# A change to a kernel

A Trainium2 kernel in raw Bass. Each change is traced through the code before it is run; then its result is given, and at the end why.

## The inputs

From the reference program:

~~~python
kernel_name = 'mk_decoder_preln_d1_seqx_r4_f5f559'
~~~

The reference program's inputs, by name, type and shape:

~~~text
x: float32 [4, 512, 512]
ctx_2048: float32 [4, 512, 512]
L0_attn_Wq: float32 [512, 2048]
L0_attn_bq: float32 [2048]
L0_attn_Wk: float32 [512, 2048]
L0_attn_bk: float32 [2048]
L0_attn_Wv: float32 [512, 2048]
L0_attn_bv: float32 [2048]
L0_attn_Wo: float32 [2048, 512]
L0_attn_bo: float32 [512]
L0_xattn_gamma: float32 []
L0_ffn_w1: float32 [1365, 512]
L0_ffn_w3: float32 [1365, 512]
L0_ffn_w2: float32 [512, 1365]
~~~

## The kernel

This version passes the check below. Parts that the changes do not touch are left out, as marked.

~~~python
from collections import namedtuple
from contextlib import ExitStack
import concourse.bass as bass
from concourse import mybir
F32 = mybir.dt.float32
F32R = mybir.dt.float32r
I32 = mybir.dt.int32
ACT = mybir.ActivationFunctionType
ALU = mybir.AluOpType
AX = mybir.AxisListType.X
P = 128
B, T, C = 4, 512, 512
CK = C // P
TJ = T // P
# ... lines 15 to 22 left out
HID = int(2 * C * 4 / 3)
HC = -(-HID // P)
HP = HC * P
# ... lines 26 to 86 left out
def decoder_block(nc, x, ctx, wk, wq, wo, wvt, bk, bq, bv_col, bo, gamma, w1t, w3t, w2t, out):
    x1_dram = nc.dram_tensor("x1_scratch", [B, T, C], F32, kind="Internal").ap()
    stat_dram = nc.dram_tensor("stat_scratch", [B, T, 2], F32, kind="Internal").ap()
# ... lines 90 to 94 left out
    with stack:
# ... lines 96 to 98 left out
        for name in (
# ... lines 100 to 107 left out
            "x1d_in0", "x1d_in1", "kd_in0", "kd_in1", "vd_in", "gam_in", "w_in", "w2_in", "x2_in", "x2_kept", "r_half", "u0_ready", "u1_ready", "u0_free", "u1_free", "gh2", "gl2", "y_ready", "st_in", "xq", "qh", "ql", "kh", "kl", "vth",
            "s_ready", "s_free", "t_ready", "t_free", "r_ready", "r_free",
            "xmx", "xrinv", "xpn", "pxh", "x3n", "x3h", "link_b",
# ... lines 111 to 113 left out
        ident = stack.enter_context(nc.sbuf_tensor("ident", [P, P], F32))
# ... lines 115 to 126 left out
        bank = [stack.enter_context(nc.psum_tensor(f"bank{i}", [P, 512], F32)) for i in range(8)]
        CREDIT = {"dve": ("y", "u0_free", "u1_free"), "pool": ("gl2",), "sp": ("y_out",)}
# ... lines 129 to 150 left out
        KB = 1024
# ... lines 152 to 185 left out
        w13 = put("w13", 0, [P, 2, CK, HID], F32R)
        vd, th = put("vd", 43 * KB, [P, C]), put("th", 45 * KB, [P, T])
# ... lines 188 to 194 left out
        x3h, x3l = put("x3h", 112 * KB, [P, CK, T], F32R), put("x3l", 120 * KB, [P, CK, T], F32R)
        kl = put("kl", 128 * KB, [P, 2, C], F32R)
        uu, gf = put("uu", 132 * KB, [P, T]), put("gf", 134 * KB, [P, T])
        gth, gtl = put("gth", 136 * KB, [P, HC, T], F32R), put("gtl", 158 * KB, [P, HC, T], F32R)
        w2 = put("w2", 180 * KB, [P, HC, C], F32R)
        mem.close()
        u_bank, y_bank = bank[5:7], [bank[7], bank[5]]
        main = Mem(x1d=x1d, kd=kd, vd=vd, qst=qst, kh=kh, kl=kl, vts=vts, pe_x=pe_x, pxh=pxh, pxl=pxl, x2=x2,
                   s=bank[0:2], t=bank[2:4], r=bank[4], ring=2)
# ... lines 204 to 237 left out
        U_PIECES = 2 * HC
# ... lines 239 to 243 left out
        def t_x3(b, t):
            return b * T_TILES + (V_TILES + 4 * XH + t)
# ... lines 246 to 251 left out
        def x3_bank(b, t):
            return bank[4 + t % 2] if b == 0 else main.t[t_x3(0, t) % 2]
# ... lines 254 to 259 left out
        def sp_head(sp, m, b, h):
# ... lines 261 to 268 left out
            for half in range(2):
                part = slice(XD * half, XD * (half + 1))
# ... lines 271 to 297 left out
        def sp_w2(sp):
            sp.wait_ge(s["out_ready"], PASSES * GROUPS * PB * HG)
            for b in range(B - PB, B):
                sp.wait_ge(s[f"x1_out{b}"], 16)
            full = HC - 1
            sp.dma_start(w2[:, 0:full, :].bitcast(F32), wq_dram[2][0:full * P, :].rearrange("(c p) n -> p c n", p=P)).then_inc(s["w2_in"], 16)
            sp.dma_start(w2[0:chunk_rows(full), full, :].bitcast(F32), wq_dram[2][full * P:HID, :]).then_inc(s["w2_in"], 16)
        def sp_w13(sp, w):
            if w == 0:
                sp.wait_ge(s["a_ready"], A["M", PASSES - 1, GROUPS - 1, CK - 1, PB - 1] + 1)
                for v in range(3):
                    sp.wait_ge(s[f"w_stored{v}"], 16 * (TERNARY // 3))
            else:
                sp.wait_ge(s["wal_pool"], wal_pool(PASSES, 0))
                sp.wait_ge(s["wbl"], CK * load(PASSES, 0))
            sp.dma_start(w13[:, w].bitcast(F32), wq_dram[w].rearrange("(c p) n -> p c n", p=P)).then_inc(s["w_in"], 16)
        def stage_b_sp(sp):
            p = PASSES - 1
            sp_w13(sp, 1)
            sp_x2_back(sp)
            sp.wait_ge(s["a_ready"], A["R", p, GROUPS - 1, CK - 1, 1] + 1)
            sp_stats(sp, 1)
            sp_head(sp, main, 1, 0)
            sp_head(sp, main, 1, 1)
            sp_x1_data(sp, p, 0)
            sp_x1_stat(sp, p, 0)
            sp_x1_data(sp, p, 1)
            sp_head(sp, main, 1, 2)
            sp_w2(sp)
            sp_x1_stat(sp, p, 1)
            sp.wait_ge(s["x2_kept"], TJ)
            sp.dma_start(main.x2[:], x1_dram[1].rearrange("(t p) c -> p t c", p=P)).then_inc(s["x2_in"], 16)
            for h in range(3, XH):
                sp_head(sp, main, 1, h)
            for b in range(2, B):
                sp_rows(sp, b, b - 2)
            sp_rows(sp, None, B - 2)
            sp_rows(sp, None, B - 1)
            sp.wait_ge(s["y_out"], 1 + 16 * TJ * B)
            sp.wait_ge(s["gate_dve"], B)
            sp.wait_ge(s["gate_pool"], B * S_TILES)
            sp.wait_ge(s["gate_sp"], 1)
        def pe_vt(pe, m, b, h):
            pe.wait_ge(s["vd_in"], b * 16 * V_TILES + 16 * (h // 2 + 1))
            pe_wait(pe, "t_free", t_v(b, h), m.ring)
            tb = m.t[t_v(0, h) % 2]
            for c in range(CK):
                mm = pe.transpose(tb[:, c * P:(c + 1) * P], m.vd[:, c * P:(c + 1) * P], ident[:])
            mm.then_inc(s["t_ready"], 1)
        def pe_wait(pe, free, index, ring):
            if index >= ring:
                pe.wait_ge(s[free], index - (ring - 1))
        def pe_pt(pe, m, b, h, q):
            pe.wait_ge(s["xpn"], b * S_TILES + (4 * h + q + 1))
            pe_wait(pe, "t_free", t_p(b, h, q), m.ring)
            tb = m.t[t_p(0, h, q) % 2]
            for c in range(CK):
                mm = pe.transpose(tb[:, c * P:(c + 1) * P], m.pe_x[:, q, c * P:(c + 1) * P], ident[:])
            mm.then_inc(s["t_ready"], 1)
        def pe_sx(pe, m, b, h, q):
            if q == 0:
                pe.wait_ge(s["ql"], b * XH + (h + 1))
                pe.wait_ge(s["kl"], b * XH + (h + 1))
            pe_wait(pe, "s_free", b * S_TILES + (4 * h + q), m.ring)
            lhs = m.qst[:, h % 2, q * P:(q + 1) * P]
            pe.matmul(m.s[q % 2][:], lhs, m.kh[:, h % 2, :], start=True, stop=False)
            pe.matmul(m.s[q % 2][:], lhs, m.kl[:, h % 2, :], start=False, stop=True).then_inc(s["s_ready"], 1)
        def pe_ret(pe, m, b, h, half):
            n = b * XH + h
            pe.wait_ge(s["t_free"], t_p(b, h, 2 * half + 1) + 1)
            if half == 0:
                pe_wait(pe, "r_free", n, 1)
            cols = slice(2 * P * half, 2 * P * (half + 1))
            for c in range(CK):
                lhs = m.vts[:, h % 4, c, :]
                pe.matmul(m.r[:, cols], lhs, m.pxh[:, c, cols], start=c == 0, stop=False)
                mm = pe.matmul(m.r[:, cols], lhs, m.pxl[:, c, cols], start=False, stop=c == CK - 1)
            mm.then_inc(s["r_ready"], 1)
        def pe_up(pe, f, piece):
            i, w = piece // 2, piece % 2
            m = chunk_rows(i)
# ... lines 379 to 405 stand in the diff
            tb = x3_bank(b, t)
            for c in range(CK):
                mm = pe.transpose(tb[:, c * P:(c + 1) * P], pe_x[:, t, c * P:(c + 1) * P], ident[:])
            mm.then_inc(s["t_ready"], 1)
        def pe_turn(pe, b, f, nxt):
            for h in range(XH):
# ... lines 412 to 418 stand in the diff
                        if q == 1 and h >= 2:
                            pe_ret(pe, main, b, h - 2, 1)
                        if q == 3 and h >= 1:
                            pe_ret(pe, main, b, h - 1, 0)
# ... lines 423 to 442 stand in the diff
            if f is not None:
                pe_down(pe, f, TJ - 1)
            if b is not None:
                for t in range(2, TJ):
                    pe_x3(pe, b, t)
        def stage_b_pe(pe):
            turns(lambda b, f, nxt: pe_turn(pe, b, f, nxt))
        def act_prep(act, m, b, h):
            n, slot = b * XH + h, h % 2
            act.wait_ge(s[f"kd_in{slot}"], b * 128 + 32 * (h // 2 + 1))
            if h >= 2 or b > 0:
                act.wait_ge(s["s_ready"], b * S_TILES + 4 * (h - 1))
            act.activation(m.kh[:, slot, :], m.kd[:, slot, :], ACT.Copy).then_inc(s["kh"], 1)
            act.wait_ge(s["xq"], n + 1)
            act.activation(m.qst[:, slot, :], m.x1d[:, slot, :], ACT.Copy).then_inc(s["qh"], 1)
        def v_tile(m, h):
            tb = m.t[t_v(0, h) % 2][:].rearrange("p (c e n) -> p e c n", e=2, n=XD)
            return tb, m.vts[:, h % 4:h % 4 + 2, :, 0:XD], m.vts[:, h % 4:h % 4 + 2, :, XD:P]
        def act_vt(act, m, b, h):
            tb, high, low = v_tile(m, h)
            act.wait_ge(s["t_ready"], t_v(b, h) + 1)
            act.activation(high, tb, ACT.Copy).then_inc(s["vth"], 1)
        def act_px(act, m, b, h, q):
            tb = m.t[t_p(0, h, q) % 2][:].rearrange("p (c n) -> p c n", n=P)
            act.wait_ge(s["t_ready"], t_p(b, h, q) + 1)
            act.activation(m.pxh[:, :, q * P:(q + 1) * P], tb, ACT.Copy).then_inc(s["pxh"], 1)
        def act_exp(act, m, b, h, q):
            act.wait_ge(s["xmx"], b * S_TILES + (4 * h + q + 1))
            act.activation(m.pe_x[:, q, :], m.s[q % 2][:], ACT.Exp, bias=xmx[:, q:q + 1],
                           accum_out=xrs[:, q:q + 1]).then_inc(s["s_free"], 1)
        def act_tanh(act, f, piece):
            i, w = piece // 2, piece % 2
            m = chunk_rows(i)
            n = f * HC + i
            if w == 0:
                act.wait_ge(s["u0_ready"], n + 1)
                act.wait_ge(s["u0_free"], 1 + n)
                act.activation(th[0:m, :], u_bank[0][0:m, :], ACT.Tanh, scale=wthr[0:m, 0, 0:1]).then_inc(s["tanh"], 1)
        def act_gate(act, f, piece):
            i, w = piece // 2, piece % 2
            m = chunk_rows(i)
            if w:
                act.wait_ge(s["u1_free"], 1 + f * HC + i + 1)
                act.activation(gth[0:m, i, :], gf[0:m, :], ACT.Copy).then_inc(s["gh2"], 1)
        def act_keep(act, f, t):
            act.wait_ge(s["x3n"], (f + 1) * TJ)
            act.wait_ge(s["y_out"], 1 + f * (16 * TJ))
            act.activation(x2res[:, t, :], x2[:, t, :], ACT.Copy).then_inc(s["x2_kept"], 1)
        def act_x3(act, b, t):
            tb = x3_bank(b, t)[:].rearrange("p (c n) -> p c n", n=P)
            act.wait_ge(s["t_ready"], t_x3(b, t) + 1)
            act.activation(x3h[:, :, t * P:(t + 1) * P], tb, ACT.Copy).then_inc(s["x3h"], 1)
        def act_turn(act, b, f, nxt):
            for n in range(S_TILES):
                h, q = n // 4, n % 4
                if f is not None:
# ... lines 499 to 509 stand in the diff
                    if n < TJ:
                        act_keep(act, f, n)
                    for piece in pieces(n - GATE_LAG):
                        act_gate(act, f, piece)
            if f is not None:
                for n in range(S_TILES, S_TILES + GATE_LAG):
                    for piece in pieces(n - TANH_LAG):
                        act_tanh(act, f, piece)
                    for piece in pieces(n - GATE_LAG):
                        act_gate(act, f, piece)
            if b is not None:
                for q in range(4):
                    act_px(act, main, b, XH - 1, q)
                if nxt is not None:
                    act_prep(act, main, nxt, 0)
                for t in range(TJ):
                    act_x3(act, b, t)
        def stage_b_act(act):
            turns(lambda b, f, nxt: act_turn(act, b, f, nxt))
        def dve_q(dve, m, b, h):
            n, slot = b * XH + h, h % 2
            dve.wait_ge(s[f"x1d_in{slot}"], b * 128 + 32 * (h // 2 + 1))
            if h == 0:
                dve.wait_ge(s["st_in"], b * 32 + 32)
            dve.tensor_scalar(m.x1d[:, slot, :], m.x1d[:, slot, :], stx[:, h, 0:1], stx[:, h, 1:2],
                              ALU.subtract, ALU.mult).then_inc(s["xq"], 1)
        def dve_vt(dve, m, b, h):
            tb, high, low = v_tile(m, h)
            dve.wait_ge(s["vth"], b * V_TILES + (h // 2 + 1))
            dve.tensor_tensor(low, tb, high.bitcast(F32), ALU.subtract).then_inc(s["t_free"], 1)
        def dve_px(dve, m, b, h, q):
            tb = m.t[t_p(0, h, q) % 2][:].rearrange("p (c n) -> p c n", n=P)
            dve.wait_ge(s["pxh"], b * S_TILES + (4 * h + q + 1))
            dve.tensor_tensor(m.pxl[:, :, q * P:(q + 1) * P], tb, m.pxh[:, :, q * P:(q + 1) * P].bitcast(F32),
                              ALU.subtract).then_inc(s["t_free"], 1)
        def dve_max(dve, m, b, h, q):
            dve.wait_ge(s["s_ready"], b * S_TILES + (4 * h + q + 1))
            dve.reduce_max(xmx[:, q:q + 1], m.s[q % 2][:], axis=AX, negate=True).then_inc(s["xmx"], 1)
        def dve_rinv(dve, m, b, h, q):
            dve.wait_ge(s["s_free"], b * S_TILES + (4 * h + q + 1))
            dve.reciprocal(xri[:, q:q + 1], xrs[:, q:q + 1]).then_inc(s["xrinv"], 1)
        def dve_ret(dve, m, b, h):
            n = b * XH + h
            rows_ = slice(XD * (h % 2), XD * (h % 2) + XD)
            dve.wait_ge(s["r_ready"], 2 * n + 2)
            dst = m.x2[rows_, h // 2, :]
            if h == 0:
                dve.wait_ge(s["x2_in"], b * 16 + 16)
            dve.tensor_tensor(dst, dst, m.r[0:XD, :], ALU.add).then_inc(s["r_half"], 1)
            dve.wait_ge(s["r_half"], n + 1)
            dve.tensor_tensor(dst, dst, m.r[XD:P, :], ALU.add).then_inc(s["r_free"], 1)
        def dve_moments(dve, m, b, t):
            dve.wait_ge(s["r_free"], b * XH + 2 * (t + 1))
            dve.bn_stats(bst_b[:, t, :], m.x2[:, t, :])
        def dve_up(dve, f, piece):
            i, w = piece // 2, piece % 2
            m = chunk_rows(i)
            n = f * HC + i
            if w == 0:
                dve.wait_ge(s["tanh"], n + 1)
                dve.wait_ge(s["u1_free"], 1 + n)
                dve.scalar_tensor_tensor(uu[0:m, :], th[0:m, :], 1.0, u_bank[0][0:m, :], ALU.add, ALU.mult).then_inc(s["u0_free"], 1)
            else:
                dve.wait_ge(s["u1_ready"], n + 1)
                dve.wait_ge(s["u0_free"], 1 + n + 1)
                dve.wait_ge(s["gl2"], 1 + n)
                dve.scalar_tensor_tensor(gf[0:m, :], uu[0:m, :], wscale[0:m, 0:1], u_bank[1][0:m, :], ALU.mult, ALU.mult).then_inc(s["u1_free"], 1)
        def dve_y(dve, f, t):
            dve.wait_ge(s["y_ready"], f * TJ + (t + 1))
            if t == 0:
                dve.wait_ge(s["x2_kept"], f * TJ + TJ)
            dve.scalar_tensor_tensor(x2res[:, t, :], y_bank[t % 2][:], wmean[:, 2:3], x2res[:, t, :],
                                     ALU.mult, ALU.add).then_inc(s["y"], 1)
        def dve_moments_back(dve, t):
            dve.wait_ge(s["x2_back"], 16)
            dve.bn_stats(bst_b[:, t, :], x2[:, t, :])
        def dve_x3(dve, b, count):
            def link(ins):
                count[0] += 1
                ins.then_inc(s["link_b"], 1)
                dve.wait_ge(s["link_b"], b * LINK_B + count[0])
            dve.wait_ge(s["r_free"], b * XH + XH)
            i = dve.bn_stats(bst_b[:, TJ - 1, :], x2[:, TJ - 1, :])
            link(i)
            gate(dve, "dve")
            for t in range(TJ):
                i = dve.bn_aggr(mv_b[:, t, :], bst_b[:, t, :])
            link(i)
            link(dve.tensor_copy(nvar_b[:], mv_b[:, :, 1]))
            newton_rsqrt(dve, link, rstd_b[:], ntmp_b[:], nvar_b[:])
            assert count[0] == LINK_B, count
        def dve_x3n(dve, b, t):
            dve.wait_ge(s["t_ready"], t_x3(b, 0))
            dve.tensor_scalar(pe_x[:, t, :], x2[:, t, :], mv_b[:, t, 0:1], rstd_b[:, t:t + 1], ALU.subtract, ALU.mult).then_inc(s["x3n"], 1)
        def dve_x3l(dve, b, t):
            tb = x3_bank(b, t)[:].rearrange("p (c n) -> p c n", n=P)
            dve.wait_ge(s["x3h"], b * TJ + (t + 1))
            dve.tensor_tensor(x3l[:, :, t * P:(t + 1) * P], tb, x3h[:, :, t * P:(t + 1) * P].bitcast(F32),
                              ALU.subtract).then_inc(s["t_free"], 1)
        def dve_turn(dve, b, f, nxt, between=None):
            for n in range(S_TILES):
                h, q = n // 4, n % 4
                if b is not None:
# ... lines 613 to 619 stand in the diff
                        dve_up(dve, f, piece)
                if b is not None:
                    if h:
# ... lines 623 to 631 stand in the diff
            if f is not None:
                for n in range(S_TILES, S_TILES + TANH_LAG):
                    for piece in pieces(n - TANH_LAG):
                        dve_up(dve, f, piece)
            if b is not None:
                dve_rinv(dve, main, b, XH - 1, 3)
                dve_px(dve, main, b, XH - 1, 0)
                dve_ret(dve, main, b, XH - 2)
                dve_px(dve, main, b, XH - 1, 1)
                dve_px(dve, main, b, XH - 1, 2)
                dve_moments(dve, main, b, TJ - 2)
                if nxt is not None:
                    dve_q(dve, main, nxt, 0)
            if f is not None:
                dve_y(dve, f, 0)
            if b is not None:
                dve_px(dve, main, b, XH - 1, 3)
                dve_ret(dve, main, b, XH - 1)
                dve_x3(dve, b, [0])
                for t in range(TJ):
                    dve_x3n(dve, b, t)
            if f is not None:
                for t in range(1, TJ - 1):
                    dve_y(dve, f, t)
            if b is not None:
                dve_x3l(dve, b, 0)
                dve_x3l(dve, b, 1)
            if f is not None:
                dve_y(dve, f, TJ - 1)
            if b is not None:
                for t in range(2, TJ):
                    dve_x3l(dve, b, t)
        def stage_b_dve(dve, link):
            def attention_rest(n):
                if n < 4:
                    dve_x1(dve, link, PASSES - 1, 1, n)
            turns(lambda b, f, nxt: dve_turn(dve, b, f, nxt, attention_rest if f == 0 else None))
        def pool_prep(pool, m, b, h):
            n, slot = b * XH + h, h % 2
            pool.wait_ge(s["kh"], n + 1)
            pool.tensor_tensor(m.kl[:, slot, :], m.kd[:, slot, :], m.kh[:, slot, :].bitcast(F32), ALU.subtract).then_inc(s["kl"], 1)
            pool.wait_ge(s["qh"], n + 1)
            pool.wait_ge(s["kl"], n + 1)
            pool.tensor_tensor(m.qst[XD:P, slot, :], m.x1d[XD:P, slot, :], m.qst[XD:P, slot, :].bitcast(F32), ALU.subtract).then_inc(s["ql"], 1)
            pool.wait_ge(s["ql"], n + 1)
        def pool_prob(pool, m, b, h, q):
            pool.wait_ge(s["xrinv"], b * S_TILES + (4 * h + q + 1))
            gate(pool, "pool")
            pool.tensor_scalar(m.pe_x[:, q, :], m.pe_x[:, q, :], xri[:, q:q + 1], gam[:], ALU.mult, ALU.mult).then_inc(s["xpn"], 1)
        def pool_up(pool, f, piece):
            i, w = piece // 2, piece % 2
            if w:
                m = chunk_rows(i)
                pool.wait_ge(s["gh2"], f * HC + (i + 1))
                pool.tensor_tensor(gtl[0:m, i, :], gf[0:m, :], gth[0:m, i, :].bitcast(F32), ALU.subtract).then_inc(s["gl2"], 1)
        def pool_turn(pool, b, f, nxt):
            for n in range(S_TILES):
                h, q = n // 4, n % 4
                if b is not None:
                    if n:
                        pool_prob(pool, main, b, (n - 1) // 4, (n - 1) % 4)
                    if q == 0 and h + 1 < XH:
                        pool_prep(pool, main, b, h + 1)
                if f is not None:
                    for piece in pieces(n - GATE_LAG):
                        pool_up(pool, f, piece)
            if b is not None:
                pool_prob(pool, main, b, XH - 1, 3)
            if f is not None:
                for n in range(S_TILES, S_TILES + GATE_LAG):
                    for piece in pieces(n - GATE_LAG):
                        pool_up(pool, f, piece)
            if nxt is not None:
                pool_prep(pool, main, nxt, 0)
        def stage_b_pool(pool):
            turns(lambda b, f, nxt: pool_turn(pool, b, f, nxt))
        def halves(ap):
            v = ap.rearrange("(p j) c -> p j c", j=TJ)
            return v[:, 0:2], v[:, 2:4]
        def sp_rows_in(sp, p, i):
# ... lines 712 to 870 left out
        def pe_gram(pe, p, i):
            for c in range(CK):
                u = A["G", p, i, c]
                pe_bank(pe, u)
                for j in range(TJ):
# ... lines 876 to 880 left out
                    mm = three_passes(pe, a_bank(u)[:], ph[:, i, j, c * P:(c + 1) * P], pl[:, i, j, c * P:(c + 1) * P],
                                      ph[:, i, j, :], pl[:, i, j, :], j == 0, j == TJ - 1)
                mm.then_inc(s["a_ready"], 1)
        def pe_m_tile(pe, p, g, c, i, ks):
# ... lines 885 to 889 left out
            for k in ks:
                if c == 0 and i == 0:
                    wait_a(pe, p, g, k)
                mm = three_passes(pe, a_bank(u)[:], gh[i][:, k, c * P:(c + 1) * P], gl[i][:, k, c * P:(c + 1) * P],
                                  wah[:, k, :], wal[:, k, :], k == 0, k == CK - 1)
            if CK - 1 in ks:
                mm.then_inc(s["a_ready"], 1)
# ... lines 897 to 899 left out
        def pe_s(pe, p, g, c):
            pe.wait_ge(s["a_free"], A["M", p, g, c, PB - 1] + 1)
            pe.wait_ge(s["wbl"], CK * load(p, g) + c + 1)
            for pr in range(2):
# ... lines 904 to 906 left out
                for h in range(2):
                    col = (2 * pr + h) * P
                    mm = three_passes(pe, pair_bank(pr)[:, 256 * h:256 * (h + 1)],
# ... lines 910 to 912 left out
                if c == CK - 1:
                    mm.then_inc(s["s_done"], 1)
        def pe_t(pe, p, g):
            for pr in range(2):
# ... lines 917 to 920 left out
                elif p:
                    pe.wait_ge(s["t_free"], t_p(0, XH - 1, 3) + 1)
                if n >= 2:
                    pe.wait_ge(s["att_free"], n - 1)
                for q in range(4):
                    mm = pe.transpose(late_bank(pr)[:, q * P:(q + 1) * P], pw[:, pr, q * P:(q + 1) * P], ident[:])
                mm.then_inc(s["att_ready"], 1)
        def pe_t_early(pe, g, pr, before):
            p = PASSES - 1
            pe.wait_ge(s["s_read"], pair(p, g, pr) + 1)
            pe.wait_ge(s["t_free"], before)
            for q in range(4):
                mm = pe.transpose(early.t[0][:, q * P:(q + 1) * P], pw[:, pr, q * P:(q + 1) * P], ident[:])
            mm.then_inc(s["att_ready"], 1)
        def pe_early_scores(pe, n):
# ... lines 936 to 939 left out
            if n == 0:
                pe_vt(pe, early, 0, 0)
            elif n % 8 == 7 and h + 1 < XH:
                pe_vt(pe, early, 0, h + 1)
# ... lines 944 to 995 left out
        def pe_y_tile(pe, p, j, i, c, ts):
# ... lines 997 to 999 left out
            for t in ts:
                if c == 0 and i == 0:
                    wait_a(pe, p, GROUPS + j, t)
                mm = three_passes(pe, a_bank(u)[:], ph[:, i, t, c * P:(c + 1) * P], pl[:, i, t, c * P:(c + 1) * P],
                                  wah[:, t, :], wal[:, t, :], t == 0, t == TJ - 1)
            if TJ - 1 in ts:
                mm.then_inc(s["a_ready"], 1)
# ... lines 1007 to 1028 left out
        def pe_r(pe, p, j):
            pe.wait_ge(s["ptl"], GROUPS * p + j + 1)
            pe.wait_ge(s["wbl"], CK * load(p, GROUPS + j + 1))
            for c in range(CK):
                for hp in range(2):
                    u = A["R", p, j, c, hp]
                    pe_bank(pe, u)
                    for h in range(2):
                        col = slice(256 * h, 256 * (h + 1))
                        head, rows_ = 2 * hp + h, slice(c * P, (c + 1) * P)
                        mm = three_passes(pe, a_bank(u)[:, col], wbh[:, head, rows_], wbl[:, head, rows_],
                                          pth[:, hp, col], ptl[:, hp, col], True, True)
                    mm.then_inc(s["a_ready"], 1)
        def pe_out(pe, p, j, i, a):
# ... lines 1043 to 1050 left out
            for c in range(CK):
                mm = three_passes(pe, late_bank(n)[:], rh[:, c, a // 2, q:q + P], rl[:, c, a // 2, q:q + P],
                                  yh[:, i, c, :], yl[:, i, c, :], c == 0, c == CK - 1)
            mm.then_inc(s["out_ready"], 1)
# ... lines 1055 to 1171 left out
        def act_early_step(act, n):
            h, q = divmod(n, 4)
            if n == 0:
                act_vt(act, early, 0, 0)
            elif n % 8 == 7 and h + 1 < XH:
                act_vt(act, early, 0, h + 1)
# ... lines 1178 to 1365 left out
        def dve_early_values(dve, n):
            h, q = divmod(n, 4)
            if n == 0:
                dve_vt(dve, early, 0, 0)
            elif n % 8 == 7 and h + 1 < XH:
                dve_vt(dve, early, 0, h + 1)
# ... lines 1372 to 1625 left out
def kernel(x, ctx_2048, L0_attn_Wq, L0_attn_bq, L0_attn_Wk, L0_attn_bk, L0_attn_Wv, L0_attn_bv, L0_attn_Wo, L0_attn_bo,
# ... lines 1627 to 1635 left out
    arrays = {
        "x": x, "ctx": ctx_2048,
        "wk": by_group(L0_attn_Wk), "wq": by_group(L0_attn_Wq),
        "wo": np.asarray(L0_attn_Wo).reshape(GROUPS, P, TJ, D).transpose(0, 2, 1, 3).reshape(GROUPS, T, D),
# ... lines 1640 to 1643 left out
        "w1t": np.asarray(L0_ffn_w1).T, "w3t": np.asarray(L0_ffn_w3).T, "w2t": np.asarray(L0_ffn_w2).T,
# ... lines 1645 to 1648 left out
    out = nc.dram_tensor("out_0", (B, T, C), F32, kind="ExternalOutput").ap()
# ... lines 1650 to 1652 left out
~~~

## The check

Each version is built for the chip and then run in the instruction-level simulator with its race detector on. The run must end, and the outputs must be finite and agree with the reference within bounds. A version can fail by a data race, a semaphore race, a deadlock, NaN or inf, wrong values, a read of memory that it has not written, or a refusal by the build. The simulator fills memory that was never written with NaN and refuses most reads of bytes that still belong to an earlier tile.

## Change 1, to the kernel above

~~~diff
--- before.py
+++ after.py
@@ -379,27 +379,31 @@
             if piece == 0:
                 pe.wait_ge(s["w_in"], 32)
                 pe.wait_ge(s["out_free"], PASSES * GROUPS * PB * HG)
-                pe.wait_ge(s["t_free"], t_x3(f, TJ))
                 pe.wait_ge(s["y"], 1 + f * TJ)
             pe.wait_ge(s[f"u{w}_free"], 1 + f * HC + i)
-            for c in range(CK):
-                lhs = w13[:, w, c, i * P:i * P + m]
-                pe.matmul(u_bank[w][0:m, :], lhs, x3h[:, c, :], start=c == 0, stop=False)
-                mm = pe.matmul(u_bank[w][0:m, :], lhs, x3l[:, c, :], start=False, stop=c == CK - 1)
+            for cols in (slice(0, T // 2), slice(T // 2, T)) if piece == 0 else (slice(0, T),):
+                if piece == 0:
+                    pe.wait_ge(s["t_free"], t_x3(f, cols.stop // P))
+                for c in range(CK):
+                    lhs = w13[:, w, c, i * P:i * P + m]
+                    pe.matmul(u_bank[w][0:m, cols], lhs, x3h[:, c, cols], start=c == 0, stop=False)
+                    mm = pe.matmul(u_bank[w][0:m, cols], lhs, x3l[:, c, cols], start=False, stop=c == CK - 1)
             mm.then_inc(s[f"u{w}_ready"], 1)
-        def pe_down(pe, f, t):
-            pe.wait_ge(s["gl2"], 1 + f * HC + HC)
-            if t == 0:
+        def pe_down(pe, f, t, chunks=range(HC)):
+            if 0 in chunks and t == 0:
                 pe.wait_ge(s["w2_in"], 32)
-            if t >= 2:
+            if 0 in chunks and t >= 2:
                 pe.wait_ge(s["y"], 1 + f * TJ + (t - 1))
-            if t == 1:
+            if 0 in chunks and t == 1:
                 pe.wait_ge(s["u0_free"], 1 + f * HC + HC)
-            for i in range(HC):
+            for i in chunks:
                 k = chunk_rows(i)
+                if t == 0:
+                    pe.wait_ge(s["gl2"], 1 + f * HC + i + 1)
                 pe.matmul(y_bank[t % 2][:], gth[0:k, i, t * P:(t + 1) * P], w2[0:k, i, :], start=i == 0, stop=False)
                 mm = pe.matmul(y_bank[t % 2][:], gtl[0:k, i, t * P:(t + 1) * P], w2[0:k, i, :], start=False, stop=i == HC - 1)
-            mm.then_inc(s["y_ready"], 1)
+            if HC - 1 in chunks:
+                mm.then_inc(s["y_ready"], 1)
         def pe_x3(pe, b, t):
             pe.wait_ge(s["x3n"], b * TJ + (t + 1))
             pe_wait(pe, "t_free", t_x3(b, t), 2)
@@ -412,7 +416,7 @@
                 for q in range(4):
                     if b is not None:
                         pe_sx(pe, main, b, h, q)
-                        if q == 0 and h % 2 == 0:
+                        if q == 0 and h % 2 == 0 and h:
                             pe_vt(pe, main, b, h)
                         if h:
                             pe_pt(pe, main, b, h - 1, q)
@@ -423,20 +427,28 @@
                     if f is not None:
                         for piece in pieces(4 * h + q):
                             pe_up(pe, f, piece)
+                    if b is not None and h == 0 and q == 1:
+                        pe_vt(pe, main, b, 0)
             if b is not None:
                 pe_pt(pe, main, b, XH - 1, 0)
                 pe_ret(pe, main, b, XH - 2, 1)
                 pe_pt(pe, main, b, XH - 1, 1)
+            if f is not None:
+                pe_down(pe, f, 0, range(0, HC // 2))
+            if b is not None:
                 pe_pt(pe, main, b, XH - 1, 2)
             if f is not None:
-                pe_down(pe, f, 0)
+                pe_down(pe, f, 0, range(HC // 2, HC))
             if b is not None:
                 pe_pt(pe, main, b, XH - 1, 3)
                 pe_ret(pe, main, b, XH - 1, 0)
+            if f is not None:
+                pe_down(pe, f, 1, range(0, 3))
+            if b is not None:
                 pe_ret(pe, main, b, XH - 1, 1)
             if f is not None:
-                for t in range(1, TJ - 1):
-                    pe_down(pe, f, t)
+                pe_down(pe, f, 1, range(3, HC))
+                pe_down(pe, f, 2)
             if b is not None:
                 pe_x3(pe, b, 0)
                 pe_x3(pe, b, 1)
@@ -499,11 +511,13 @@
                     for piece in pieces(n - TANH_LAG):
                         act_tanh(act, f, piece)
                 if b is not None:
-                    if q == 0 and h % 2 == 0:
+                    if q == 0 and h % 2 == 0 and h:
                         act_vt(act, main, b, h)
                     if h:
                         act_px(act, main, b, h - 1, q)
                     act_exp(act, main, b, h, q)
+                    if h == 0 and q == 1:
+                        act_vt(act, main, b, 0)
                     if q == 0 and h + 1 < XH:
                         act_prep(act, main, b, h + 1)
                 if f is not None:
@@ -613,7 +627,7 @@
                     if q == 2 and h >= 2:
                         dve_ret(dve, main, b, h - 2)
                     dve_max(dve, main, b, h, q)
-                    if q == 0 and h % 2 == 0:
+                    if q == 0 and h % 2 == 0 and h:
                         dve_vt(dve, main, b, h)
                 if f is not None:
                     for piece in pieces(n - TANH_LAG):
@@ -623,9 +637,11 @@
                         dve_px(dve, main, b, h - 1, q)
                     if n:
                         dve_rinv(dve, main, b, (n - 1) // 4, (n - 1) % 4)
+                    if h == 0 and q == 1:
+                        dve_vt(dve, main, b, 0)
                     if q == 0 and h + 1 < XH:
                         dve_q(dve, main, b, h + 1)
-                    if q == 0 and h >= 4 and h % 2 == 0:
+                    if q == 3 and h >= 4 and h % 2 == 0:
                         dve_moments(dve, main, b, (h - 4) // 2)
                     if between:
                         between(n)
~~~

### Trace

1. The diff, hunk by hunk.
 - `pe_up`: piece 0 becomes two column halves, 0:256 and 256:512. The single wait `t_x3(f, TJ)` becomes `t_x3(f, 2)` and then `t_x3(f, 4)`. It touches `u_bank[0]`, `x3h`, `x3l`, `t_free`.
 - `pe_down`: gains `chunks`. The `gl2` wait becomes per chunk, at t == 0 only. `y_ready` is raised only with the last chunk.
 - `pe_turn` loop: `pe_vt(b, 0)` moves from n=0 to n=1, after `pe_up`.
 - `pe_turn` tail: `pe_down` 0 is split at chunk 5 around `pe_pt(7,2)`. `pe_down` 1 is split at chunk 3 around `pe_ret(7,1)`.
 - `act_turn`: `act_vt(b, 0)` moves after `act_exp(0,1)`.
 - `dve_turn`: `dve_vt(b, 0)` moves after `dve_rinv` of n=1; `dve_moments` moves from q=0 to q=3.

2. Sizes. HID = int(4096/3) = 1365, so HC = 11; `chunk_rows(10)` should be 85. The head limits and counts fit XH = 8, S_TILES = 32, TJ = 4. The banks are `u_bank` = 5 and 6, `y_bank` = 7 and 5, main.s = 0 and 1, main.t = 2 and 3, main.r = 4.

3. PSUM accumulation in the split piece 0. Is the first half lost when the second half starts with `start=c == 0`? The Trainium skill's PSUM page says that a starting matmul clears the written bits of the whole 2 KiB bank but not the data. The first half has had its last matmul (c=3, `x3l`) before the second half starts, so its values remain. `pe_ret` uses the same sequential halves. `u0_ready` is raised after the second half only, so tanh sees a complete bank. Closed by the loop order, cols outside c.

4. Operands of the first half. `x3h[:, c, 0:256]` is written by `act_x3` for t=0 and 1, and `x3l` by `dve_x3l` for t=0 and 1. `dve_x3l` waits on `x3h` and raises `t_free`. A count of `t_x3(f,2)` therefore means that tiles 0 and 1 are complete in both buffers. Tiles 2 and 3 write columns 256:512, which the first half does not read. The data operands are ordered.

5. The destination of the first half. What else did the old wait protect? `u_bank[0]` is bank 5. Its earlier users include `y_bank[1]`, covered by `y >= 1 + f * TJ`, and the x3 transposes of batch 0: `return bank[4 + t % 2] if b == 0 else ...`. For b=0, tiles t=1 and t=3 are in bank 5. ACT reads tile 3 in `act_x3(0,3)` and DVE reads it in `dve_x3l(0,3)`, which then raises `t_free` to `t_x3(0,4)`.

6. That case by number, f=0. Take base = `t_x3(0,0)`. `pe_x3(0,3)` itself waits, with ring 2, for `t_free >= base+2`. Piece 0's first half now waits for the same `base+2`, so its wait is already met when PE issues the tile 3 transposes. The first-half matmul with start then writes columns 0:256 of bank 5, where tile 3 lies across all 512 columns. The wait for `base+4` comes only before the second half. PE order keeps the matmul after the transpose, but nothing in that order holds it behind the ACT and DVE reads.

7. Other waits that could stand in.
 - `pe_sx(1,0,0)` comes first and waits on `ql`, `kl` and `s_free`. In the printed `act_turn` and `dve_turn`, `act_prep(nxt, 0)` precedes `act_x3` and `dve_q(nxt, 0)` precedes `dve_x3`, so that chain need not follow tile 3; the early order for b=0 is left out.
 - `w_in >= 32`: `sp_w13(sp, 1)` is issued before `sp_x2_back`, and `dve_moments_back` waits on `x2_back`. The weight loads do not depend on the x3 of batch 0.
 - `y >= 1` and `u0_free >= 1` at f=0 are the DVE credits. The place of the credit is left out. `gate(dve, "dve")` sits in `dve_x3`, ahead of all `dve_x3l`, but its body is not printed.
 - `out_free >= PASSES * GROUPS * PB * HG` might order it if the last evacuation followed `dve_x3l(0,3)` on its engine. That order is left out.
 So no printed line orders the read of tile 3 before the write. Finding: an unordered PE write against ACT and DVE reads in bank 5, in the first turn only. The PSUM page adds that TensorE writing a bank another engine reads is a collision.

8. Later turns, f >= 1. x3 uses main.t, banks 2 and 3, so bank 5 is shared only with y tiles 1 and 3. `y >= 1 + 4f` covers those. No such fault there.

9. `pe_down` chunk waits. At t=0, chunk i waits `gl2 >= 1 + 11f + i + 1`. For i=10 this is the old total, `1 + 11f + 11`. Pool raises `gl2` after waiting `gh2`, so `gth` and `gtl` of chunk i exist. Tiles t >= 1 come after all of t=0 on PE, whose queue already passed chunk 10's wait. Closed.

10. Can the earlier half of `pe_down(f, 0)` deadlock ahead of `pe_pt(7,2)`? Chunks 0..4 need the ACT gate, DVE up and pool up of pieces 0..9. ACT finishes its tanh and gate tail before `act_px(7, q)`, and DVE finishes its `dve_up` tail before `dve_px(7,0)`. Pool's `pool_prob(31)` needs `xrinv`, which needs scores already issued. None needs `pe_pt(7,2)`. Chunks 5..10 stay after that transpose, as the old whole did. No cycle.

11. `pe_down(f, 1, range(0,3))` waits `u0_free >= 1 + 11f + 11`, so bank 5 is drained of u. Between its parts PE runs `pe_ret(7,1)` into bank 4, so its bits are untouched. Likewise bank 7 between the halves of t=0 sees only transposes to main.t. `y_ready` rises once per tile, since `HC - 1 in chunks` holds for one call each.

12. `pe_vt(b,0)` at n=1. It still precedes the first `pe_pt`, at n=4, so the t ring order is unchanged. ACT waits for it after `act_exp(0,1)`, which needs `dve_max(0,1)`, issued before DVE's own `dve_vt`. `act_prep(b,1)` at n=0 needs `dve_q(b,1)`, at n=0 on DVE. Could `pe_up` of `pieces(1)` need a `dve_up` behind `dve_vt`? A `dve_up` of n=2 or later stands behind `dve_max(0,2)`, whose score PE issues after those pieces; that would have blocked the old kernel too. No new cycle.

13. `dve_moments` at n=19 and n=27 waits `r_free >= 8b+2` and `8b+4`. `dve_ret` of heads 0,1 ran at n=10 and 14, and of heads 2,3 at n=18 and 22. The statistics are still written well before `bn_aggr`. Closed.

14. Weighing. The reordered transposes, chunks and moments hold. The one fault found is bank 5 in turn f=0, where the halved wait also released the PSUM tile of x3(0,3). It would be met at the first FFN matmul as a race or bank conflict. An unseen order through `out_free` or the credits is the remaining way to a pass. The forecast is a data race on bank 5.

Verdict before the run: it fails with a data race (chance of passing: 40 in 100).

### Result

The version failed with a data race.

~~~text
PsumBankConflict: PSUM bank conflict (core 0): PE WRITE(bank5) and the earlier DVE READ(bank5) both use PSUM bank 5, partitions 0-31, and nothing orders them: the earlier instruction is DVE instruction #804 and engine PE is only synchronized with DVE instructions through #803.
Prior Instruction I-11311 : DVE TensorTensor wait:S[s_x3h]>=4 out=[dt.float32r@x3l_set+384:[[2048, 128], [512, 4], [1, 128]]] in=[dt.float32@bank5_set:[[512, 128], [1, 512]], dt.float32@x3h_set+384:[[2048, 128], [512, 4], [1, 128]]] op=AluOpType.subtract  update:S[s_t_free]++1
Current Instruction I-4973 :  PE Matmult wait:S[s_t_free]>=38 out=[dt.float32@bank5_set:[[512, 128], [1, 256]]] in=[dt.float32r@x3h_set:[[2048, 128], [1, 256]], dt.float32r@w13_set:[[10920, 128], [1, 128]]] start_tensor_calc=True stop_tensor_calc=False tile_size=(128, 128) tile_position=(0, 0) 
~~~

## Trying a fix

Steps 5 and 6 found this: PE's wait `s_t_free>=38` is `t_x3(0, 2)`, while DVE #804, reading `bank5` with `s_x3h>=4`, raises the count to 40. The first half at `f == 0` needs `t_x3(0, TJ)`; later turns transpose into `main.t`, so they keep the split wait.

~~~diff
--- before.py
+++ after.py
@@ -384,5 +384,5 @@
             for cols in (slice(0, T // 2), slice(T // 2, T)) if piece == 0 else (slice(0, T),):
                 if piece == 0:
-                    pe.wait_ge(s["t_free"], t_x3(f, cols.stop // P))
+                    pe.wait_ge(s["t_free"], t_x3(f, cols.stop // P if f else TJ))
                 for c in range(CK):
                     lhs = w13[:, w, c, i * P:i * P + m]
~~~

At `f == 0` both halves wait for 40, reached only after DVE has read tile 3; its own `x3h` wait puts ACT's read earlier. The kernel before the change waited for 40 here, so this adds no cycle. Turns 1 to 3 keep the early half, whose bank 5 follows `y`. The remaining risk is a second fault in the split `pe_down` or the moved `pe_vt`, which traced clean. Chance of passing: 87 in 100.

The patched version passed the check.

The run confirms that the count of 40 at `f == 0` orders the write to bank 5; the moved `pe_vt`, the split `pe_down` and the moved `dve_moments` ran only together, and the patched version was not run on a chip. The patch cures the fault. It gives up the early first half in turn 0 only. `x3_bank` is another place to mend, if left-out lines leave a bank free.

## Why change 1 failed

The waits ahead of a matmul must together cover its destination bank as well as its operands. Before the change, `pe.wait_ge(s["t_free"], t_x3(f, TJ))` served both purposes: `x3h` and `x3l` complete, and the bank drained of batch 0's odd tiles.

A chip would be exposed too: the PSUM page reports errors and wrong reads when TensorE writes a bank and quadrant that VectorE is reading, and here the write can also replace columns not yet read.

The trace in hindsight. The forecast was right, and steps 5 and 6 decided it. Step 7 rested on left-out lines (the credits, `out_free`, the early order); the result settles that none of them orders this read. Step 10 leaned on `pieces`, also left out; the patched version keeps that code and passed. Step 12 left unsaid that `pe_vt(1, 0)`, in its old place at n=0, waited likely for 39 ahead of any `pe_up` of that turn, which still would not cover tile 3. The ACT read that steps 5 to 7 name is not named by the message; its race is likely only.

To carry over. When a semaphore wait is split or lowered so that a matmul starts on part of its operands, check whether the old count also freed the destination PSUM bank and whether another wait still does, especially in a first turn where that bank has another user.
